# A change to a kernel

A Trainium2 kernel in raw Bass. Each change is traced through the code before it is run; then its result is given, and at the end why.

## The inputs

From the reference program:

~~~python
kernel_name = 'mk_xattn_seq_d1_seqx_r2_d48443'
_drawn_inputs = setup_inputs
def setup_inputs(seed: int=0):
    np.random.seed(seed)
    _w = jnp.asarray
    def _rec_inputs():
        import jax
        import jax.numpy as jnp
        _rk = jax.random.key(seed)
        x = -0.000125 + 0.9999 * jax.random.normal(jax.random.fold_in(_rk, 1), (16, 512, 512), jnp.float32)
        _lenS = 512 - jax.random.randint(jax.random.fold_in(_rk, 7), (16,), 0, max(1, 512 // 4) + 1, jnp.int32)
        _lenS2 = 120 - jax.random.randint(jax.random.fold_in(_rk, 8), (16,), 0, max(1, 120 // 4) + 1, jnp.int32)
        _ctx_512P = jax.random.normal(jax.random.fold_in(_rk, 11), (16, 16, 256), jnp.float32)
        _ctx_512c = jax.random.dirichlet(jax.random.fold_in(_rk, 511), 0.3 * jnp.ones((16,), jnp.float32), (16, 120))
        _ctx_512t = jnp.einsum('bsk,bkd->bsd', _ctx_512c, _ctx_512P)
        _ctx_512t = _ctx_512t * jax.lax.rsqrt(jnp.mean(jnp.square(_ctx_512t)) + 1e-12) * 0.953939
        ctx_512 = 0.000227908 + 0.99994 * (_ctx_512t + 0.3 * jax.random.normal(jax.random.fold_in(_rk, 611), (16, 120, 256), jnp.float32))
        return (x, ctx_512)
    x, ctx_512 = _rec_inputs()
    def _L0_xattn_setup():
        import jax, jax.numpy as jnp
        import numpy as np
        B, T, E = (8, 2048, 512)
        M, L = (128, 256)
        EPS = 1e-06
        key = jax.random.key(seed)
        ks = jax.random.split(key, 5)
        return {'emb': jax.random.normal(ks[0], (B, T, E), dtype=jnp.float32), 'latent': jax.random.normal(ks[1], (B, M, L), dtype=jnp.float32), 'Wq': jax.random.normal(ks[2], (E, E), dtype=jnp.float32) * (1.0 / np.sqrt(E)), 'bq': jnp.zeros((E,), dtype=jnp.float32), 'Wk': jax.random.normal(ks[3], (L, E), dtype=jnp.float32) * (1.0 / np.sqrt(L)), 'bk': jnp.zeros((E,), dtype=jnp.float32), 'Wv': jax.random.normal(ks[4], (L, E), dtype=jnp.float32) * (1.0 / np.sqrt(L)), 'bv': jnp.zeros((E,), dtype=jnp.float32), 'gamma': jnp.ones((E,), dtype=jnp.float32), 'beta': jnp.zeros((E,), dtype=jnp.float32)}
    _L0_xattn_all = _L0_xattn_setup()
    _L0_xattn_in = {k: v for k, v in _L0_xattn_all.items() if k in ('Wq', 'bq', 'Wk', 'bk', 'Wv', 'bv', 'gamma', 'beta')}
    del _L0_xattn_all
    return {'x': x, 'ctx_512': ctx_512, 'L0_xattn_Wq': _L0_xattn_in['Wq'], 'L0_xattn_bq': _L0_xattn_in['bq'], 'L0_xattn_Wk': _L0_xattn_in['Wk'], 'L0_xattn_bk': _L0_xattn_in['bk'], 'L0_xattn_Wv': _L0_xattn_in['Wv'], 'L0_xattn_bv': _L0_xattn_in['bv'], 'L0_xattn_gamma': _L0_xattn_in['gamma'], 'L0_xattn_beta': _L0_xattn_in['beta']}
def setup_inputs(seed=0):
    import zlib
    import numpy as np
    out = dict(_drawn_inputs(seed))
    spreads = {'L0_xattn_bq': (0.0, 0.8),
     'L0_xattn_bk': (0.0, 0.572),
     'L0_xattn_bv': (0.0, 0.306),
     'L0_xattn_gamma': (1.0, 0.2),
     'L0_xattn_beta': (0.0, 0.1)}
    factors = {}
    for name, (base, spread) in spreads.items():
        noise = np.random.default_rng([zlib.crc32(name.encode()), seed]).standard_normal(out[name].shape)
        drawn = base * np.exp(spread * noise) if base else spread * noise
        out[name] = jnp.asarray(drawn.astype(out[name].dtype))
    for name, factor in factors.items():
        out[name] = (out[name] * factor).astype(out[name].dtype)
    return out
~~~

## The kernel

This version passes the check below. Lines that stand in the diff are not repeated here, as marked.

~~~python
from contextlib import ExitStack
import concourse.bass as bass
# ... lines 3 to 8 stand in the diff
EPS = 1e-6
# ... lines 10 to 15 stand in the diff
    RJ = T // P
# ... lines 17 to 25 stand in the diff
        def bank(name, shape, dt=F32):
            return stack.enter_context(nc.psum_tensor(name, shape, dt))
        def sem(name):
            return stack.enter_context(nc.semaphore(name))
        ident = sb("ident", [P, P])
        wq_nat = sb("wq_nat", [P, EC, E])
        wk_nat = sb("wk_nat", [P, LC, E])
# ... lines 33 to 53 stand in the diff
        v_soft = sb("v_soft", [M, E])
        s_max = sb("s_max", [M, 1])
        s_neg = sb("s_neg", [M, 1])
        s_bias = sb("s_bias", [M, 1])
        s_sum = sb("s_sum", [M, 1])
        s_rec = sb("s_rec", [M, 1])
        stats = sb("stats", [P, RJ, 6])
        mean_var = sb("mean_var", [P, RJ, 2])
# ... lines 62 to 68 stand in the diff
        v_ps = bank("v_ps", [P, 512])
        g_ps = bank("g_ps", [P, 512])
        s_ps = bank("s_ps", [P, 512])
        pv_ps = [bank(f"pv_ps{i}", [P, 512]) for i in range(2)]
# ... lines 73 to 96 stand in the diff
        g_copied = sem("g_copied")
        scores_done = sem("scores_done")
        max_done = sem("max_done")
        neg_done = sem("neg_done")
        bias_done = sem("bias_done")
        probs_done = sem("probs_done")
        rec_done = sem("rec_done")
        v_soft_done = sem("v_soft_done")
        pv_done = sem("pv_done")
        y_done = sem("y_done")
        stats_done = sem("stats_done")
        aggr_done = sem("aggr_done")
        var_ready = sem("var_ready")
        rstd_done = sem("rstd_done")
        shift_done = sem("shift_done")
        norm_done = sem("norm_done")
        pool_gamma = sem("pool_gamma")
# ... lines 114 to 169 stand in the diff
            pe.wait_ge(wk_in, 16)
            for h, ps in enumerate((ctx_ps, v_ps)):
                for f in range(2 * h, 2 * h + 2):
                    for c in range(LC):
                        col = (f - 2 * h) * L + c * P
                        mm = pe.transpose(ps[:, col:col + P], wk_nat[:, c, f * P:(f + 1) * P], ident[:])
                mm.then_inc(wT_turned, 1)
            pe.wait_ge(wq_in, 16)
            qk_ps = (g_ps, s_ps)
            def turn_wq(f):
                if f >= 2:
                    pe.wait_ge(wT_copied, 2 + f - 1)
                for c in range(EC):
                    mm = pe.transpose(xT_ps[f % 2][:, c, :], wq_nat[:, c, f * P:(f + 1) * P], ident[:])
                mm.then_inc(wT_turned, 1)
            def multiply_qk(f):
                pe.wait_ge(wT_copied, 2 + f + 1)
                for c in range(LC):
                    mm = pe.matmul(qk_ps[c][:], wkT[:, f, c * P:(c + 1) * P], wqT[:, f, :],
                                   start=(f == 0), stop=(f == FC - 1))
                return mm
            turn_wq(0)
            turn_wq(1)
            multiply_qk(0)
            turn_wq(2)
            multiply_qk(1)
# ... lines 196 to 232 stand in the diff
                for j in range(RJ):
                    mm = pe.transpose(xT_ps[e % 2][:, j, :], xbuf[:, k, j, e * P:(e + 1) * P], ident[:])
                mm.then_inc(xT_turned, 1)
            def product(b, j):
                if is_in(b, 1, B) or j >= 2:
# ... lines 238 to 276 stand in the diff
            act.wait_ge(wT_turned, 2)
            act.activation(wkT[:, 2:4, :], v_ps[:].rearrange("p (f l) -> p f l", l=L), ACT.Copy)\
                .then_inc(wT_copied, 1)
            for f in range(FC):
# ... lines 281 to 345 stand in the diff
                            .then_inc(y_done, 1)
                        dve.wait_ge(y_done, RJ * (s - 1) + j + 1)
# ... lines 348 to 355 stand in the diff
                        if high == RJ:
                            dve.bn_aggr(mean_var[:, RJ - 1, :], stats[:, RJ - 1, :]).then_inc(aggr_done, 1)
                            dve.wait_ge(aggr_done, RJ * s)
                        dve.tensor_scalar(var_eps[:, low:high], mean_var[:, low:high, 1], EPS, None, ALU.add)\
# ... lines 360 to 388 stand in the diff
            pool.memset(ident[:], 0.0).then_inc(ident_set, 1)
            pool.wait_ge(ident_set, 1)
            pool.affine_select(out=ident[:], in_=ident[:], compare_op=ALU.not_equal, fill=1.0, base=0,
# ... lines 392 to 415 stand in the diff
def kernel(**inputs):
    import numpy as np
    import concourse.bacc as bacc
    from concourse.bass_utils import run_bass_kernel_spmd
    nc = bacc.Bacc("TRN2", target_bir_lowering=False, num_devices=1)
    arrays, args = {}, []
    for name in INPUTS:
        a = np.ascontiguousarray(inputs[name])
        arrays[f"in_{name}"] = a
        args.append(nc.dram_tensor(f"in_{name}", a.shape, mybir.dt.from_np(a.dtype), kind="ExternalInput").ap())
    out = nc.dram_tensor("out", arrays["in_x"].shape, F32, kind="ExternalOutput").ap()
    cross_attention(nc, *args, out)
    r = run_bass_kernel_spmd(nc, [arrays], core_ids=[0])
    return r.results[0]["out"]
~~~

## The check

Each version is built for the chip and then run in the instruction-level simulator with its race detector on. The run must end, and the outputs must be finite and agree with the reference within bounds. A version can fail by a data race, a semaphore race, a deadlock, NaN or inf, wrong values, a read of memory that it has not written, or a refusal by the build. The simulator fills memory that was never written with NaN and refuses most reads of bytes that still belong to an earlier tile.

## Change 1, to the kernel above

~~~diff
--- before.py
+++ after.py
@@ -3,6 +3,8 @@
 from concourse import mybir
 P = 128
 F32 = mybir.dt.float32
+F16 = mybir.dt.float16
+I32 = mybir.dt.int32
 ALU = mybir.AluOpType
 ACT = mybir.ActivationFunctionType
 AX = mybir.AxisListType
@@ -10,6 +12,13 @@
 RING = 4
 LOOP_FROM = 2
 POOL_J = 3
+TAIL_POOL_J = 1
+HIGH, LOW = 0, 1
+PASSES = ((HIGH, HIGH), (HIGH, LOW), (LOW, HIGH))
+EXPONENT_MASK = 0x7F800000
+SCALE_FIELD = 127 + 127 + 14
+BACK_FIELD = 14
+LEAST_BOUND = 2.0 ** -100
 def cross_attention(nc, x, ctx_in, Wq, bq, Wk, bk, Wv, bv, gamma, beta, out):
     B, T, E = x.shape
     _, M, L = ctx_in.shape
@@ -17,9 +26,10 @@
     EC = E // P
     FC = Wq.shape[1] // P
     LC = L // P
-    LOOP_TO = LOOP_FROM + (B - 1 - LOOP_FROM) // RING * RING
+    LOOP_TO = LOOP_FROM + (B - 2 - LOOP_FROM) // RING * RING
     SCALE = float(E) ** -0.5
     assert T == RJ * P and E == EC * P and L == LC * P and M <= P and EC * M + 1 <= 512
+    assert LC == 2 and FC == 4 and EC == 4 and B * L <= 2 * RJ * E
     with ExitStack() as stack:
         def sb(name, shape, dt=F32):
             return stack.enter_context(nc.sbuf_tensor(name, shape, dt))
@@ -33,21 +43,34 @@
         wqT = sb("wqT", [P, FC, E])
         wkT = sb("wkT", [P, FC, L])
         wv = sb("wv", [P, LC, E])
-        qkT = sb("qkT", [P, LC, E])
+        wv_part = sb("wv_part", [P, 2, LC, E], F16)
+        qk_part = sb("qk_part", [P, 2, LC, E], F16)
+        w_part = sb("w_part", [P, 2, LC], F16)
         bq_all = sb("bq_all", [P, E])
         bk_all = sb("bk_all", [P, E])
         bv_all = sb("bv_all", [P, E])
         gamma_all = sb("gamma_all", [P, E])
         beta_all = sb("beta_all", [P, E])
-        dot_junk = sb("dot_junk", [P, EC + LC + 1, E])
+        junk = sb("junk", [P, EC + LC + 1, E])
+        act_junk = sb("act_junk", [P, B * L], F16)
         u_col = sb("u_col", [P, EC])
         w_col = sb("w_col", [P, LC])
         d_col = sb("d_col", [P, 1])
+        own_bound = sb("own_bound", [P, 4])
+        max_bound = sb("max_bound", [P, 4])
+        bias_bound = sb("bias_bound", [P, 2])
+        bound = sb("bound", [P, 4])
+        field = sb("field", [P, 4])
+        scale = sb("scale", [P, 4])
+        back = sb("back", [P, 4])
+        back_g = sb("back_g", [P, 1])
+        back_v = sb("back_v", [P, 1])
         ctx_nat = sb("ctx_nat", [M, RING, L])
-        ctxT = sb("ctxT", [P, 2, LC, M])
+        ctxT = sb("ctxT", [P, 2, 2, LC, M], F16)
         xbuf = sb("xbuf", [P, RING, RJ, E])
+        obuf = sb("obuf", [P, 2, RJ, E])
         xT = sb("xT", [P, EC, T])
-        gT = sb("gT", [P, EC, M])
+        gT = sb("gT", [P, 2, EC, M])
         c_key = sb("c_key", [M, 2, 1])
         probs = sb("probs", [M, T])
         v_raw = sb("v_raw", [M, 2, E])
@@ -62,7 +85,7 @@
         var_eps = sb("var_eps", [P, RJ])
         neg_mean = sb("neg_mean", [P, RJ])
         minus_half = sb("minus_half", [P, RJ])
-        rstd = sb("rstd", [P, 2, RJ])
+        rstd = sb("rstd", [P, RJ])
         shift = sb("shift", [P, RJ])
         xT_ps = [bank(f"xT_ps{i}", [P, RJ, P]) for i in range(2)]
         ctx_ps = bank("ctx_ps", [P, 512])
@@ -73,24 +96,34 @@
         ctxT_v = ctx_ps[:, 0:LC * M].rearrange("p (c m) -> p c m", m=M)
         g_v = g_ps[:, 0:EC * M].rearrange("p (c m) -> p c m", m=M)
         ckey_v = g_ps[0:M, EC * M:EC * M + 1]
+        ctx_all = obuf[0:M].rearrange("m q j e -> m (q j e)")[:, 0:B * L]
         ident_set = sem("ident_set")
+        bound_cleared = sem("bound_cleared")
         wk_in = sem("wk_in")
         wq_in = sem("wq_in")
         wv_in = sem("wv_in")
+        ctx_all_in = sem("ctx_all_in")
         biases_in = sem("biases_in")
         ctx_loaded = [sem(f"ctx_loaded{k}") for k in range(RING)]
         x_in = [sem(f"x_in{k}") for k in range(RING)]
-        stored = [sem(f"stored{k}") for k in range(RING)]
+        obuf_free = [sem(f"obuf_free{q}") for q in range(2)]
         wT_turned = sem("wT_turned")
         wT_copied = sem("wT_copied")
         qk_done = sem("qk_done")
-        qk_copied = sem("qk_copied")
+        act_bounds = sem("act_bounds")
+        dve_bounds = sem("dve_bounds")
+        max_bounds = sem("max_bounds")
+        scales_step = sem("scales_step")
+        scales_done = sem("scales_done")
+        high_split = sem("high_split")
+        low_split = sem("low_split")
         dots_done = sem("dots_done")
         half_set = sem("half_set")
         xT_turned = sem("xT_turned")
         xT_copied = sem("xT_copied")
         ctx_turned = sem("ctx_turned")
-        ctx_copied = sem("ctx_copied")
+        ctx_high = sem("ctx_high")
+        ctx_low = sem("ctx_low")
         v_done = sem("v_done")
         v_copied = sem("v_copied")
         g_done = sem("g_done")
@@ -114,56 +147,64 @@
         pool_out = sem("pool_out")
         dve_gamma = sem("dve_gamma")
         dve_out = sem("dve_out")
-        def dma_count(b, k):
-            return 4 * b - 4 * k + 16
+        tail_out = [sem(f"tail_out{j}") for j in range(RJ)]
+        tail_stored = sem("tail_stored")
         def slots(eng, slot):
             for s in range(LOOP_FROM):
-                slot(s, s % RING)
+                slot(s, s % RING, s // RING)
             with eng.Fori(0, (LOOP_TO - LOOP_FROM) // RING) as turn:
-                for i in range(RING):
-                    slot(turn * RING + (LOOP_FROM + i), (LOOP_FROM + i) % RING)
-            for s in range(LOOP_TO, B + 1):
-                slot(s, s % RING)
+                for i in range(LOOP_FROM, LOOP_FROM + RING):
+                    slot(turn * RING + i, i % RING, turn + i // RING)
+            for s in range(LOOP_TO, B + 2):
+                slot(s, s % RING, s // RING)
         def is_in(s, low, high):
             return low <= s < high if isinstance(s, int) else True
+        def obuf_fills(k, r):
+            return 16 * (r * (RING // 2) + (k - 2) // 2 + 1)
+        def pool_share(s):
+            return TAIL_POOL_J if isinstance(s, int) and s == B + 1 else POOL_J
         block = stack.enter_context(nc.Block())
         @block.sync
         def _(sp):
-            sp.dma_start(wk_nat[:], Wk.rearrange("(c p) f -> p c f", p=P)).then_inc(wk_in, 16)
-            sp.dma_start(wq_nat[:], Wq.rearrange("(c p) f -> p c f", p=P)).then_inc(wq_in, 16)
             def load_x(b, k):
                 sp.dma_start(xbuf[:, k], x[bass.ds(b, 1)].rearrange("o (p j) e -> p (o j) e", j=RJ))\
                     .then_inc(x_in[k], 16)
             def load_ctx(b, k):
                 sp.dma_start(ctx_nat[:, k], ctx_in[bass.ds(b, 1)].rearrange("o m l -> m (o l)"))\
                     .then_inc(ctx_loaded[k], 16)
-            load_x(0, 0)
+            sp.dma_start(wk_nat[:], Wk.rearrange("(c p) f -> p c f", p=P)).then_inc(wk_in, 16)
+            sp.dma_start(wq_nat[:], Wq.rearrange("(c p) f -> p c f", p=P)).then_inc(wq_in, 16)
+            sp.dma_start(ctx_all.rearrange("m (b l) -> m b l", l=L), ctx_in.rearrange("b m l -> m b l"))\
+                .then_inc(ctx_all_in, 16)
             load_ctx(0, 0)
             sp.dma_start(wv[:], Wv.rearrange("(c p) e -> p c e", p=P)).then_inc(wv_in, 16)
             load_ctx(1, 1)
+            load_x(0, 0)
             load_x(1, 1)
-            def slot(s, k):
-                kn = (k + 2) % RING
+            def slot(s, k, r):
+                k2 = (k + 2) % RING
+                if is_in(s, 2, B - 2):
+                    sp.wait_ge(ctx_turned, s - 1)
+                if is_in(s, 0, B - 2):
+                    load_ctx(s + 2, k2)
+                if is_in(s, 2, B - 2):
+                    sp.wait_ge(norm_done, POOL_J * (s - 1))
+                    sp.wait_ge(dve_gamma, (RJ - POOL_J) * (s - 1))
+                if is_in(s, 0, B - 2):
+                    load_x(s + 2, k2)
                 if is_in(s, 2, B + 1):
                     sp.wait_ge(pool_out, s - 1)
                     sp.wait_ge(dve_out, s - 1)
                     sp.dma_start(out[bass.ds(s - 2, 1)].rearrange("o (p j) e -> p (o j) e", j=RJ),
-                                 xbuf[:, kn]).then_inc(stored[kn], 16)
-                if is_in(s, 2, B - 2):
-                    sp.wait_ge(ctx_turned, s - 1)
-                if is_in(s, 0, B - 2):
-                    load_ctx(s + 2, kn)
-                if is_in(s, 2, B - 2):
-                    sp.wait_ge(stored[kn], dma_count(s - 2, kn))
-                if is_in(s, 0, B - 2):
-                    load_x(s + 2, kn)
+                                 obuf[:, k % 2]).then_inc(obuf_free[k % 2], 16)
             slots(sp, slot)
-            k = (B - 1) % RING
-            sp.wait_ge(pool_out, B)
-            sp.wait_ge(dve_out, B)
-            sp.dma_start(out[B - 1].rearrange("(p j) e -> p j e", j=RJ), xbuf[:, k]).then_inc(stored[k], 16)
-            for b in range(B - RING, B):
-                sp.wait_ge(stored[b % RING], dma_count(b, b % RING))
+            for j in (*range(TAIL_POOL_J, RJ), *range(TAIL_POOL_J)):
+                sp.wait_ge(tail_out[j], 1)
+                sp.dma_start(out[B - 1].rearrange("(p j) e -> p j e", j=RJ)[:, j], obuf[:, (B - 1) % 2, j])\
+                    .then_inc(tail_stored, 16)
+            sp.wait_ge(obuf_free[0], 16 * (B // 2 + 1))
+            sp.wait_ge(obuf_free[1], 16 * (B // 2))
+            sp.wait_ge(tail_stored, 16 * RJ)
         @block.tensor
         def _(pe):
             pe.wait_ge(ident_set, 2)
@@ -196,37 +237,43 @@
             turn_wq(3)
             multiply_qk(2)
             multiply_qk(3).then_inc(qk_done, 1)
-            def turn_ctx(b, k):
+            def turn_ctx(b, k, r):
                 if is_in(b, 1, B):
-                    pe.wait_ge(ctx_copied, b)
-                pe.wait_ge(ctx_loaded[k], dma_count(b, k))
+                    pe.wait_ge(ctx_low, b)
+                pe.wait_ge(ctx_loaded[k], 16 * (r + 1))
                 for c in range(LC):
                     mm = pe.transpose(ctxT_v[:, c, :], ctx_nat[:, k, c * P:(c + 1) * P], ident[0:M, 0:M])
                 mm.then_inc(ctx_turned, 1)
-            def context(b, k):
-                pe.wait_ge(ctx_copied, b + 1)
+            def context_v(b, k):
+                pe.wait_ge(ctx_low, b + 1)
                 if is_in(b, 1, B):
                     pe.wait_ge(v_copied, b)
-                for c in range(LC):
-                    mm = pe.matmul(v_ps[0:M, :], ctxT[:, k % 2, c, :], wv[:, c, :],
-                                   start=(c == 0), stop=(c == LC - 1))
+                steps = [(c, *parts) for c in range(LC) for parts in PASSES]
+                for n, (c, of_ctx, of_w) in enumerate(steps):
+                    mm = pe.matmul(v_ps[0:M, :], ctxT[:, k % 2, of_ctx, c, :], wv_part[:, of_w, c, :],
+                                   start=(n == 0), stop=(n == len(steps) - 1))
                 mm.then_inc(v_done, 1)
-                if is_in(b, 1, B):
+            def context_g(b, k, half):
+                if half == 0 and is_in(b, 1, B):
                     pe.wait_ge(g_copied, b)
-                for e in range(EC):
-                    for c in range(LC):
-                        pe.matmul(g_v[:, e, :], qkT[:, c, e * P:(e + 1) * P], ctxT[:, k % 2, c, :],
-                                  start=(c == 0), stop=(c == LC - 1))
-                for c in range(LC):
-                    mm = pe.matmul(ckey_v, ctxT[:, k % 2, c, :], w_col[:, c:c + 1],
-                                   start=(c == 0), stop=(c == LC - 1))
-                mm.then_inc(g_done, 1)
+                steps = [(c, *parts) for c in range(LC) for parts in PASSES]
+                for e in range(half * EC // 2, (half + 1) * EC // 2):
+                    for n, (c, of_w, of_ctx) in enumerate(steps):
+                        pe.matmul(g_v[:, e, :], qk_part[:, of_w, c, e * P:(e + 1) * P],
+                                  ctxT[:, k % 2, of_ctx, c, :], start=(n == 0), stop=(n == len(steps) - 1))
+                if half == 1:
+                    for n, (c, of_ctx, of_w) in enumerate(steps):
+                        mm = pe.matmul(ckey_v, ctxT[:, k % 2, of_ctx, c, :], w_part[:, of_w, c:c + 1],
+                                       start=(n == 0), stop=(n == len(steps) - 1))
+                    mm.then_inc(g_done, 1)
             pe.wait_ge(wT_copied, 1)
-            turn_ctx(0, 0)
-            pe.wait_ge(wv_in, 16)
-            pe.wait_ge(qk_copied, 2)
-            pe.wait_ge(dots_done, EC + LC + 1)
-            context(0, 0)
+            turn_ctx(0, 0, 0)
+            turn_ctx(1, 1, 0)
+            pe.wait_ge(high_split, 3)
+            pe.wait_ge(low_split, 3)
+            context_v(0, 0)
+            context_g(0, 0, 0)
+            context_g(0, 0, 1)
             def turn_x(s, k, e):
                 if is_in(s, 1, B) or e >= 2:
                     pe.wait_ge(xT_copied, EC * s + e - 1)
@@ -238,39 +285,49 @@
                     pe.wait_ge(y_done, RJ * b + j - 1)
                 pe.matmul(pv_ps[j % 2][:], probs[:, j * P:(j + 1) * P], v_soft[:],
                           start=True, stop=True).then_inc(pv_done, 1)
-            def slot(s, k):
+            def slot(s, k, r):
                 main, last = is_in(s, 0, B), is_in(s, 1, B + 1)
+                more = is_in(s, 0, B - 1)
+                k1 = (k + 1) % RING
                 if main:
-                    pe.wait_ge(x_in[k], dma_count(s, k))
+                    pe.wait_ge(x_in[k], 16 * (r + 1))
                     turn_x(s, k, 0)
                     turn_x(s, k, 1)
+                if more:
+                    context_v(s + 1, k1)
+                if main:
+                    turn_x(s, k, 2)
+                    turn_x(s, k, 3)
                 if last:
                     pe.wait_ge(v_soft_done, s)
                     product(s - 1, 0)
-                if main:
-                    turn_x(s, k, 2)
+                if more:
+                    context_g(s + 1, k1, 0)
                 if last:
                     product(s - 1, 1)
-                if main:
-                    turn_x(s, k, 3)
+                if more:
+                    context_g(s + 1, k1, 1)
+                if is_in(s, 0, B - 2):
+                    turn_ctx(s + 2, (k + 2) % RING, r + (k + 2) // RING)
                 if last:
                     product(s - 1, 2)
                     product(s - 1, 3)
-                if is_in(s, 0, B - 1):
-                    turn_ctx(s + 1, (k + 1) % RING)
                 if main:
                     pe.wait_ge(g_copied, s + 1)
                     for e in range(EC):
                         pe.wait_ge(xT_copied, EC * s + e + 1)
-                        mm = pe.matmul(s_ps[0:M, :], gT[:, e, :], xT[:, e, :], start=(e == 0), stop=(e == EC - 1))
+                        mm = pe.matmul(s_ps[0:M, :], gT[:, k % 2, e, :], xT[:, e, :],
+                                       start=(e == 0), stop=(e == EC - 1))
                     mm.then_inc(scores_done, 1)
-                if is_in(s, 0, B - 1):
-                    context(s + 1, (k + 1) % RING)
             slots(pe, slot)
         @block.scalar
         def _(act):
             for row, to in ((bk, bk_all), (bq, bq_all), (bv, bv_all), (gamma, gamma_all), (beta, beta_all)):
                 act.dma_start(to[:], row.partition_broadcast(P)).then_inc(biases_in, 16)
+            act.wait_ge(bound_cleared, 1)
+            act.wait_ge(wk_in, 16)
+            act.activation(act_junk[:, 0:LC * E].rearrange("p (c e) -> p c e", e=E), wk_nat[:], ACT.Abs,
+                           accum_out=own_bound[:, 1:2]).then_inc(act_bounds, 1)
             act.wait_ge(wT_turned, 1)
             act.activation(wkT[:, 0:2, :], ctx_ps[:].rearrange("p (f l) -> p f l", l=L), ACT.Copy)\
                 .then_inc(wT_copied, 1)
@@ -281,65 +338,162 @@
                 act.wait_ge(wT_turned, 3 + f)
                 act.activation(wqT[:, f, :].rearrange("p (c q) -> p c q", q=P), xT_ps[f % 2][:], ACT.Copy)\
                     .then_inc(wT_copied, 1)
+            act.wait_ge(act_bounds, 1)
+            act.wait_ge(ctx_all_in, 16)
+            act.activation(act_junk[0:M, :], ctx_all, ACT.Abs, accum_out=own_bound[0:M, 0:1]).then_inc(act_bounds, 1)
+            act.wait_ge(scales_done, 1)
             act.wait_ge(qk_done, 1)
-            act.activation(qkT[:, 0, :], g_ps[:], ACT.Copy).then_inc(qk_copied, 1)
-            act.activation(qkT[:, 1, :], s_ps[:], ACT.Copy).then_inc(qk_copied, 1)
-            def copy_ctx(b, k):
+            act.activation(qk_part[:, HIGH, 0, :], g_ps[:], ACT.Copy, scale=scale[:, 1:2]).then_inc(high_split, 1)
+            act.activation(qk_part[:, HIGH, 1, :], s_ps[:], ACT.Copy, scale=scale[:, 1:2]).then_inc(high_split, 1)
+            def ctx_to_high(b, k):
                 act.wait_ge(ctx_turned, b + 1)
-                act.activation(ctxT[:, k % 2], ctxT_v, ACT.Copy).then_inc(ctx_copied, 1)
-            copy_ctx(0, 0)
-            def slot(s, k):
+                if is_in(b, 2, B):
+                    act.wait_ge(g_done, b - 1)
+                act.activation(ctxT[:, k % 2, HIGH], ctxT_v, ACT.Copy, scale=scale[:, 0:1]).then_inc(ctx_high, 1)
+            ctx_to_high(0, 0)
+            act.activation(wv_part[:, HIGH], wv[:], ACT.Copy, scale=scale[:, 2:3]).then_inc(high_split, 1)
+            ctx_to_high(1, 1)
+            def slot(s, k, r):
+                kn = (k - 2) % RING
+                def copy_xT(e):
+                    act.wait_ge(xT_turned, EC * s + e + 1)
+                    act.activation(xT[:, e, :].rearrange("p (j q) -> p j q", q=P), xT_ps[e % 2][:], ACT.Copy)\
+                        .then_inc(xT_copied, 1)
                 if is_in(s, 0, B):
-                    for e in range(EC):
-                        act.wait_ge(xT_turned, EC * s + e + 1)
-                        act.activation(xT[:, e, :].rearrange("p (j q) -> p j q", q=P), xT_ps[e % 2][:], ACT.Copy)\
-                            .then_inc(xT_copied, 1)
-                if is_in(s, 0, B - 1):
-                    copy_ctx(s + 1, (k + 1) % RING)
-                if is_in(s, 0, B):
-                    act.wait_ge(bias_done, s + 1)
+                    copy_xT(0)
+                if is_in(s, 1, B + 1):
+                    act.wait_ge(bias_done, s)
                     act.activation(probs[:], s_ps[0:M, :], ACT.Exp, bias=s_bias[:], scale=SCALE,
                                    accum_out=s_sum[:]).then_inc(probs_done, 1)
-                    act.wait_ge(rec_done, s + 1)
-                    act.wait_ge(v_copied, s + 1)
-                    act.activation(v_soft[:], v_raw[:, k % 2], ACT.Copy, scale=s_rec[:]).then_inc(v_soft_done, 1)
+                if is_in(s, 0, B):
+                    copy_xT(1)
                 if is_in(s, 1, B + 1):
-                    kb = (k - 1) % RING
-                    act.wait_ge(shift_done, s)
-                    for j in range(POOL_J):
-                        act.activation(xbuf[:, kb, j, :], xbuf[:, kb, j, :], ACT.Identity,
-                                       bias=shift[:, j:j + 1], scale=rstd[:, kb % 2, j:j + 1]).then_inc(norm_done, 1)
+                    act.wait_ge(rec_done, s)
+                    act.wait_ge(v_copied, s)
+                    act.activation(v_soft[:], v_raw[:, (k + 1) % 2], ACT.Copy, scale=s_rec[:]).then_inc(v_soft_done, 1)
+                if is_in(s, 0, B):
+                    copy_xT(2)
+                    copy_xT(3)
+                if is_in(s, 2, B + 2):
+                    act.wait_ge(shift_done, s - 1)
+                    act.wait_ge(obuf_free[k % 2], obuf_fills(k, r))
+                    for j in range(pool_share(s)):
+                        act.activation(obuf[:, k % 2, j, :], xbuf[:, kn, j, :], ACT.Identity,
+                                       bias=shift[:, j:j + 1], scale=rstd[:, j:j + 1]).then_inc(norm_done, 1)
+                if is_in(s, 0, B - 2):
+                    ctx_to_high(s + 2, k + 2)
             slots(act, slot)
         @block.vector
         def _(dve):
             dve.memset(minus_half[:], -0.5).then_inc(half_set, 1)
+            dve.memset(own_bound[:], 0.0).then_inc(bound_cleared, 1)
             dve.wait_ge(biases_in, 5 * 16)
             dve.wait_ge(wk_in, 16)
             for c in range(LC):
-                dve.scalar_tensor_tensor(dot_junk[:, c], wk_nat[:, c], 1.0, bq_all[:], ALU.mult, ALU.mult,
+                dve.scalar_tensor_tensor(junk[:, c], wk_nat[:, c], 1.0, bq_all[:], ALU.mult, ALU.mult,
                                          accum_out=w_col[:, c:c + 1]).then_inc(dots_done, 1)
-            dve.scalar_tensor_tensor(dot_junk[:, LC], bk_all[:], 1.0, bq_all[:], ALU.mult, ALU.mult,
+            dve.wait_ge(wq_in, 16)
+            dve.wait_ge(bound_cleared, 1)
+            dve.tensor_reduce(own_bound[:, 2:3], wq_nat[:].rearrange("p c e -> p (c e)"), AX.X, ALU.max,
+                              apply_absolute_value=True).then_inc(dve_bounds, 1)
+            dve.tensor_reduce(bias_bound[:, 0:1], bq_all[:], AX.X, ALU.max, apply_absolute_value=True)\
+                .then_inc(dve_bounds, 1)
+            dve.tensor_reduce(bias_bound[:, 1:2], bv_all[:], AX.X, ALU.max, apply_absolute_value=True)\
+                .then_inc(dve_bounds, 1)
+            for c in range(EC):
+                dve.scalar_tensor_tensor(junk[:, LC + c], wq_nat[:, c], 1.0, bk_all[:], ALU.mult, ALU.mult,
+                                         accum_out=u_col[:, c:c + 1]).then_inc(dots_done, 1)
+            dve.scalar_tensor_tensor(junk[:, LC + EC], bk_all[:], 1.0, bq_all[:], ALU.mult, ALU.mult,
                                      accum_out=d_col[:]).then_inc(dots_done, 1)
-            dve.wait_ge(wq_in, 16)
-            for c in range(EC):
-                dve.scalar_tensor_tensor(dot_junk[:, LC + 1 + c], wq_nat[:, c], 1.0, bk_all[:], ALU.mult, ALU.mult,
-                                         accum_out=u_col[:, c:c + 1]).then_inc(dots_done, 1)
+            dve.wait_ge(wv_in, 16)
+            dve.tensor_reduce(own_bound[:, 3:4], wv[:].rearrange("p c e -> p (c e)"), AX.X, ALU.max,
+                              apply_absolute_value=True).then_inc(dve_bounds, 1)
+            step = 0
+            def scales(instruction):
+                nonlocal step
+                step += 1
+                instruction.then_inc(scales_step, 1)
+                dve.wait_ge(scales_step, step)
+            def exact_scales(low, high):
+                scales(dve.tensor_scalar(bound[:, low:high], bound[:, low:high], LEAST_BOUND, None, ALU.max))
+                scales(dve.tensor_scalar(field[:, low:high].bitcast(I32), bound[:, low:high].bitcast(I32),
+                                         EXPONENT_MASK, None, ALU.bitwise_and))
+                scales(dve.tensor_scalar(scale[:, low:high].bitcast(I32), field[:, low:high].bitcast(I32),
+                                         -1.0, float(SCALE_FIELD << 23), ALU.mult, ALU.add))
+                scales(dve.tensor_scalar(back[:, low:high].bitcast(I32), field[:, low:high].bitcast(I32),
+                                         float(BACK_FIELD << 23), None, ALU.subtract))
+            dve.wait_ge(max_bounds, 1)
+            scales(dve.tensor_copy(bound[:, 0:1], max_bound[:, 0:1]))
+            scales(dve.tensor_tensor(bound[:, 1:2], max_bound[:, 2:3], bias_bound[:, 0:1], ALU.max))
+            scales(dve.tensor_tensor(bound[:, 1:2], bound[:, 1:2], max_bound[:, 1:2], ALU.mult))
+            scales(dve.tensor_copy(bound[:, 2:3], max_bound[:, 3:4]))
+            exact_scales(0, 3)
+            scales(dve.tensor_tensor(back_g[:], back[:, 0:1], back[:, 1:2], ALU.mult))
+            dve.tensor_tensor(back_v[:], back[:, 0:1], back[:, 2:3], ALU.mult).then_inc(scales_done, 1)
+            dve.wait_ge(scales_done, 1)
             dve.wait_ge(dots_done, EC + LC + 1)
-            def context(b, k):
+            def low_part(out_, in_, by, high, n):
+                dve.wait_ge(high_split, n)
+                dve.scalar_tensor_tensor(out_, in_, by, high, ALU.mult, ALU.subtract).then_inc(low_split, 1)
+            scales(dve.tensor_scalar(w_part[:, HIGH], w_col[:], scale[:, 1:2], None, ALU.mult))
+            dve.scalar_tensor_tensor(w_part[:, LOW], w_col[:], scale[:, 1:2], w_part[:, HIGH],
+                                     ALU.mult, ALU.subtract)
+            low_part(qk_part[:, LOW, 0, :], g_ps[:], scale[:, 1:2], qk_part[:, HIGH, 0, :], 1)
+            low_part(qk_part[:, LOW, 1, :], s_ps[:], scale[:, 1:2], qk_part[:, HIGH, 1, :], 2)
+            def ctx_to_low(b, k):
+                dve.wait_ge(ctx_high, b + 1)
+                dve.scalar_tensor_tensor(ctxT[:, k % 2, LOW], ctxT_v, scale[:, 0:1], ctxT[:, k % 2, HIGH],
+                                         ALU.mult, ALU.subtract).then_inc(ctx_low, 1)
+            ctx_to_low(0, 0)
+            low_part(wv_part[:, LOW], wv[:], scale[:, 2:3], wv_part[:, HIGH], 3)
+            ctx_to_low(1, 1)
+            def copy_v(b, k):
                 dve.wait_ge(v_done, b + 1)
                 if is_in(b, 2, B):
                     dve.wait_ge(v_soft_done, b - 1)
-                dve.tensor_tensor(v_raw[:, k % 2], v_ps[0:M, :], bv_all[0:M, :], ALU.add).then_inc(v_copied, 1)
+                dve.scalar_tensor_tensor(v_raw[:, k % 2], v_ps[0:M, :], back_v[0:M, :], bv_all[0:M, :],
+                                         ALU.mult, ALU.add).then_inc(v_copied, 1)
+            def copy_g(b, k):
                 dve.wait_ge(g_done, b + 1)
-                if is_in(b, 2, B):
-                    dve.wait_ge(bias_done, b - 1)
-                dve.tensor_scalar(c_key[:, k % 2], ckey_v, d_col[0:M, :], None, ALU.add)
-                dve.tensor_tensor(gT[:], g_v, u_col[:].unsqueeze(2).broadcast_to([P, EC, M]), ALU.add)\
-                    .then_inc(g_copied, 1)
-            context(0, 0)
-            def slot(s, k):
-                kb = (k - 1) % RING
-                if is_in(s, 1, B + 1):
+                dve.tensor_scalar(c_key[:, k % 2], ckey_v, back_g[0:M, :], d_col[0:M, :], ALU.mult, ALU.add)
+                dve.scalar_tensor_tensor(gT[:, k % 2], g_v, back_g[:], u_col[:].unsqueeze(2).broadcast_to([P, EC, M]),
+                                         ALU.mult, ALU.add).then_inc(g_copied, 1)
+            copy_v(0, 0)
+            copy_g(0, 0)
+            def slot(s, k, r):
+                kb, kn = (k - 1) % RING, (k - 2) % RING
+                softmax, finish = is_in(s, 1, B + 1), is_in(s, 2, B + 2)
+                groups = range(pool_share(s), RJ)
+                if softmax:
+                    dve.wait_ge(scores_done, s)
+                    dve.tensor_reduce(s_max[:], s_ps[0:M, :], AX.X, ALU.max).then_inc(max_done, 1)
+                    dve.wait_ge(max_done, s)
+                    dve.tensor_scalar(s_neg[:], s_max[:], c_key[:, (k + 1) % 2], -SCALE, ALU.add, ALU.mult)\
+                        .then_inc(neg_done, 1)
+                    dve.wait_ge(neg_done, s)
+                    dve.tensor_scalar(s_bias[:], c_key[:, (k + 1) % 2], SCALE, s_neg[:], ALU.mult, ALU.add)\
+                        .then_inc(bias_done, 1)
+                if finish:
+                    dve.wait_ge(rstd_done, s - 1)
+                    dve.wait_ge(obuf_free[k % 2], obuf_fills(k, r))
+                    for j in groups:
+                        dve.scalar_tensor_tensor(obuf[:, k % 2, j, :], xbuf[:, kn, j, :], neg_mean[:, j:j + 1],
+                                                 gamma_all[:], ALU.add, ALU.mult).then_inc(dve_gamma, 1)
+                if softmax:
+                    dve.wait_ge(probs_done, s)
+                    dve.reciprocal(s_rec[:], s_sum[:]).then_inc(rec_done, 1)
+                if finish:
+                    for j in groups:
+                        dve.wait_ge(dve_gamma, (RJ - POOL_J) * (s - 2) + j - groups[0] + 1)
+                        last = dve.scalar_tensor_tensor(obuf[:, k % 2, j, :], obuf[:, k % 2, j, :],
+                                                        rstd[:, j:j + 1], beta_all[:], ALU.mult, ALU.add)
+                        if not is_in(s, 2, B + 1):
+                            last.then_inc(tail_out[j], 1)
+                    if is_in(s, 2, B + 1):
+                        last.then_inc(dve_out, 1)
+                if is_in(s, 0, B - 1):
+                    copy_v(s + 1, k + 1)
+                if softmax:
                     for j in range(RJ):
                         dve.wait_ge(pv_done, RJ * (s - 1) + j + 1)
                         dve.tensor_tensor(xbuf[:, kb, j, :], pv_ps[j % 2][:], xbuf[:, kb, j, :], ALU.add)\
@@ -348,8 +502,8 @@
                         dve.bn_stats(stats[:, j, :], xbuf[:, kb, j, :]).then_inc(stats_done, 1)
                         if j:
                             dve.bn_aggr(mean_var[:, j - 1, :], stats[:, j - 1, :]).then_inc(aggr_done, 1)
-                    if is_in(s, 2, B + 1):
-                        dve.wait_ge(shift_done, s - 1)
+                        if j == 1 and is_in(s, 0, B - 1):
+                            copy_g(s + 1, k + 1)
                     dve.wait_ge(stats_done, RJ * s)
                     dve.wait_ge(aggr_done, RJ * s - 1)
                     for low, high in ((0, RJ - 1), (RJ - 1, RJ)):
@@ -360,29 +514,10 @@
                             .then_inc(var_ready, 1)
                         dve.tensor_scalar(neg_mean[:, low:high], mean_var[:, low:high, 0], -1.0, None, ALU.mult)\
                             .then_inc(var_ready, 1)
-                if is_in(s, 0, B):
-                    dve.wait_ge(scores_done, s + 1)
-                    dve.tensor_reduce(s_max[:], s_ps[0:M, :], AX.X, ALU.max).then_inc(max_done, 1)
-                    dve.wait_ge(max_done, s + 1)
-                    dve.tensor_scalar(s_neg[:], s_max[:], c_key[:, k % 2], -SCALE, ALU.add, ALU.mult)\
-                        .then_inc(neg_done, 1)
-                    dve.wait_ge(neg_done, s + 1)
-                    dve.tensor_scalar(s_bias[:], c_key[:, k % 2], SCALE, s_neg[:], ALU.mult, ALU.add)\
-                        .then_inc(bias_done, 1)
-                    dve.wait_ge(probs_done, s + 1)
-                    dve.reciprocal(s_rec[:], s_sum[:]).then_inc(rec_done, 1)
-                if is_in(s, 1, B + 1):
-                    dve.wait_ge(rstd_done, s)
-                    for j in range(POOL_J, RJ):
-                        dve.scalar_tensor_tensor(xbuf[:, kb, j, :], xbuf[:, kb, j, :], neg_mean[:, j:j + 1],
-                                                 gamma_all[:], ALU.add, ALU.mult).then_inc(dve_gamma, 1)
-                    dve.wait_ge(dve_gamma, (RJ - POOL_J) * s)
-                    for j in range(POOL_J, RJ):
-                        last = dve.scalar_tensor_tensor(xbuf[:, kb, j, :], xbuf[:, kb, j, :],
-                                                        rstd[:, kb % 2, j:j + 1], beta_all[:], ALU.mult, ALU.add)
-                    last.then_inc(dve_out, 1)
-                if is_in(s, 0, B - 1):
-                    context(s + 1, (k + 1) % RING)
+                elif is_in(s, 0, B - 1):
+                    copy_g(s + 1, k + 1)
+                if is_in(s, 0, B - 2):
+                    ctx_to_low(s + 2, k + 2)
             slots(dve, slot)
         @block.gpsimd
         def _(pool):
@@ -392,24 +527,34 @@
                                pattern=[[-1, P]], channel_multiplier=1).then_inc(ident_set, 1)
             pool.wait_ge(half_set, 1)
             pool.wait_ge(biases_in, 5 * 16)
-            def slot(s, k):
-                if not is_in(s, 1, B + 1):
-                    return
-                kb = (k - 1) % RING
-                pool.wait_ge(var_ready, 4 * s)
-                if is_in(s, 2, B + 1):
-                    pool.wait_ge(norm_done, POOL_J * (s - 1))
-                pool.tensor_tensor(rstd[:, kb % 2], var_eps[:], minus_half[:], ALU.pow).then_inc(rstd_done, 1)
-                pool.wait_ge(rstd_done, s)
-                pool.tensor_tensor(shift[:], neg_mean[:], rstd[:, kb % 2], ALU.mult).then_inc(shift_done, 1)
-                for j in range(POOL_J):
-                    pool.wait_ge(norm_done, POOL_J * (s - 1) + j + 1)
-                    pool.tensor_tensor(xbuf[:, kb, j, :], xbuf[:, kb, j, :], gamma_all[:], ALU.mult)\
-                        .then_inc(pool_gamma, 1)
-                pool.wait_ge(pool_gamma, POOL_J * s)
-                pool.tensor_tensor(xbuf[:, kb, 0:POOL_J, :], xbuf[:, kb, 0:POOL_J, :],
-                                   beta_all[:].unsqueeze(1).broadcast_to([P, POOL_J, E]), ALU.add)\
-                    .then_inc(pool_out, 1)
+            pool.wait_ge(act_bounds, 2)
+            pool.wait_ge(dve_bounds, 4)
+            pool.partition_all_reduce(max_bound[:], own_bound[:], P, bass.bass_isa.ReduceOp.max).then_inc(max_bounds, 1)
+            for q in range(2):
+                pool.sem_inc(obuf_free[q], 16)
+            def slot(s, k, r):
+                share = pool_share(s)
+                if is_in(s, 2, B + 2):
+                    for j in range(share):
+                        pool.wait_ge(norm_done, POOL_J * (s - 2) + j + 1)
+                        pool.tensor_tensor(obuf[:, k % 2, j, :], obuf[:, k % 2, j, :], gamma_all[:], ALU.mult)\
+                            .then_inc(pool_gamma, 1)
+                    pool.wait_ge(pool_gamma, POOL_J * (s - 2) + share)
+                    if share == POOL_J:
+                        pool.tensor_tensor(obuf[:, k % 2, 0:share, :], obuf[:, k % 2, 0:share, :],
+                                           beta_all[:].unsqueeze(1).broadcast_to([P, share, E]), ALU.add)\
+                            .then_inc(pool_out, 1)
+                    else:
+                        for j in range(share):
+                            pool.tensor_tensor(obuf[:, k % 2, j, :], obuf[:, k % 2, j, :], beta_all[:], ALU.add)\
+                                .then_inc(tail_out[j], 1)
+                if is_in(s, 1, B + 1):
+                    pool.wait_ge(var_ready, 4 * s)
+                    if is_in(s, 2, B + 1):
+                        pool.wait_ge(dve_out, s - 1)
+                    pool.tensor_tensor(rstd[:], var_eps[:], minus_half[:], ALU.pow).then_inc(rstd_done, 1)
+                    pool.wait_ge(rstd_done, s)
+                    pool.tensor_tensor(shift[:], neg_mean[:], rstd[:], ALU.mult).then_inc(shift_done, 1)
             slots(pool, slot)
 INPUTS = ["x", "ctx_512", "L0_xattn_Wq", "L0_xattn_bq", "L0_xattn_Wk", "L0_xattn_bk", "L0_xattn_Wv",
           "L0_xattn_bv", "L0_xattn_gamma", "L0_xattn_beta"]
~~~

### Trace

1. The hunks in order.
 - Constants: F16, I32, TAIL_POOL_J, PASSES and the exponent fields. LOOP_TO is built on B - 2.
 - Buffers: fp16 parts (`wv_part`, `qk_part`, `w_part`, `ctxT`), bound and scale tiles, `obuf`, a doubled `gT`, and a single `rstd`.
 - `ctx_all` aliases `obuf`.
 - Semaphores: `obuf_free`, `high_split`, `low_split`, `ctx_high`, `ctx_low`, `tail_out` and the bounds and scales group.
 - SP: loads no longer wait for stores, and outputs leave from `obuf`.
 - PE: three fp16 passes, with context one slot ahead.
 - ACT: Abs sums, the high parts, exp one slot later, and norm two slots later.
 - DVE: scales, low parts and a reordered slot. `shift_done` is no longer waited on.
 - Pool: all-reduce, `sem_inc`, gamma and beta on `obuf`, then rstd and shift.

2. Loop bounds. B=16 gives LOOP_TO = 2 + 12//4*4 = 14. Slots 0 and 1 are static, 2..13 run as three turns, and 14..17 are static. In the loop `is_in` returns True. The tightest ranges there are (2, B-2) = 2..13 and (0, B-2), and both hold. `turn + i//RING` equals s//4: turn 0, i=5 gives s=5, r=1. All of these agree.

3. `obuf_free`. `obuf_fills(k, r)`: s=2 gives 16, s=3 gives 16, s=4 (k=0, r=1) gives 16*(2-1+1)=32, and s=17 (k=1, r=4) gives 128. The Pool's `sem_inc` gives the first 16. Stores in slots 2,4..16 give bank 0 a total of 144, and stores 3..15 give bank 1 a total of 128. Could the DMA meet the first wait? The first store waits for `pool_out` 1 and `dve_out` 1, which follow that wait, so it cannot. The alias `ctx_all` (4096 floats, exactly `obuf`) is read by ACT before `act_bounds` 2. The Pool waits for that before `sem_inc`, so the alias is closed.

4. Scales. The bound's exponent field f lies in 27..254. The scale field is (268-f)<<23, a multiple of 2^23 exact in fp32 and below 2^31. Scaled bounds are below 2^15, so fp16 does not overflow. Each dependent DVE step waits on `scales_step`. `bias_bound[:, 0:1]` is covered through `dve_bounds` 4, the Pool and `max_bounds`. `wv`, read by ACT without its own wait, is covered by DVE's `wv_in` wait and then `scales_done`. The context bound is a sum, about 2^11. Typical values scale to about 8 and leave a low part near 2^-8, still well resolved. The values hold.

5. Prologue cycle? PE `turn_ctx(1, 1, 0)` waits for `ctx_low` 1. DVE gives it after `ctx_high` 1 and `low_part` 2, and neither needs a later PE instruction. ACT's `wv` high part comes before its wait for `ctx_turned` 2, and DVE's third `low_part` needs only `high_split` 3. No cycle. `g_ps` and `s_ps` are read by ACT and then DVE, one bank at a time, behind `high_split`. PE rewrites `g_ps` after `low_split` 3.

6. Middle slot s=5 for deadlock. `context_v(6)` needs `ctx_low` 7 and `v_copied` 6, both from DVE slot 4. `turn_x(5,3)` needs `xT_copied` 22, ACT's second copy, after exp of batch 4. That exp needs `bias_done` 5, from `scores_done` 5 in PE slot 4. DVE at j=1 runs `copy_g(6)`, needing `g_done` 7. PE issues half 1 before product 2, so no cycle. `gT[:, 0]` was last read by scores of batch 4, already covered by `scores_done` 5. `s_ps` is rewritten after `v_soft_done` 5, hence after exp.

7. `ctxT`, `v_raw`, `xbuf`. `ctx_to_high(7)` waits for `g_done` 6, so batch 5 has finished with the half. `copy_v(6)` waits for `v_soft_done` 5. `load_x(7)` waits for `norm_done` 12 and `dve_gamma` 4, the last reads of batch 3. All are closed by those counts.

8. Small statistics tiles. In slot s the Pool runs `pool.tensor_tensor(rstd[:], ...).then_inc(rstd_done, 1)`, waits for it, then runs `pool.tensor_tensor(shift[:], neg_mean[:], rstd[:], ALU.mult).then_inc(shift_done, 1)`, which reads `neg_mean`. In slot s+1 DVE rewrites `neg_mean` twice. The lines that guarded this, `if is_in(s, 2, B + 1): dve.wait_ge(shift_done, s - 1)`, are gone. Does something else cover the read?
 DVE slot 2 waits for `rstd_done` 1. That signals the instruction before shift, so it covers `var_eps` only.
 `obuf_free[0]` 16 was posted before slot 0.

9. The other DVE waits in slot 2 before the write, apart from those on DVE's own `max_done`, `neg_done` and `dve_gamma`, followed backwards:
 - `scores_done` 2 comes from PE slot 1, and nothing there waits for shift.
 - `probs_done` 2 and `v_soft_done` 2 are ACT slot 2 instructions placed before `act.wait_ge(shift_done, s - 1)`. ACT slot 1 has no norm.
 - `v_done` 3 and `g_done` 3 need `ctx_low` 3, from the end of DVE slot 1, whose `ctx_high` 3 is from ACT slot 1.
 - `pv_done` 5..8 need `v_soft_done` 2, `xT_copied` 10, and PE's passage through `turn_ctx(4)`, hence SP's `load_ctx(4)`. That load waits for `ctx_turned` 1 and sits before SP's slot-2 wait on `pool_out`.
 - `y_done`, `stats_done` and `aggr_done` are DVE's own.
 None leads to `shift_done` 1.

10. The same at s=5. `ctx_loaded` for batch 7 follows SP slot 4, whose `pool_out` 3 comes from Pool slot 4 ahead of that slot's rstd and shift. `obuf_free[1]` 32 follows the slot 3 store. ACT's slot 4 norm waited for `shift_done` 3, not 4. So the Pool's fourth shift and DVE's slot 5 `neg_mean` writes remain unordered. Each engine has its own stream, and the Trainium skill's architecture page says they synchronize only through semaphores. The read normally ends well before the write, so values would probably come out right, but the order is not enforced.

11. Remaining places. `shift` and `rstd` are rewritten after all `norm_done` counts and after `dve_out` s-1. The tail counts are 46 for `norm_done` and 16..18 for `dve_gamma`, which match `TAIL_POOL_J` = 1. SBUF use totals about 142 KiB. `sem_inc` and `partition_all_reduce` are builder calls whose limits the printed lines do not show.

12. Weighing. The deadlock, count and numeric checks close. The open item is `neg_mean`: a Pool read for shift against the next slot's DVE write, first met in slot 2, with no wait on any path. A detector that follows semaphore order should report a data race. If it only judges actual overlap in time, the version could pass. The forecast is a data race on `neg_mean`.

Verdict before the run: it fails with a data race (chance of passing: 17 in 100).

### Result

The version failed with a data race.

~~~text
RaceCondition: Single-core race (core 0)
WRITE(neg_mean) without proper synchronization with prior op READ(neg_mean) which is Pool instruction #12, but this WRITE is only synchronized with Pool instructions through #11.
Prior Instruction I-1791 :  PL TensorTensor wait:S[rstd_done]>=1 out=[dt.float32@shift_set:[[4, 128], [1, 4]]] in=[dt.float32@neg_mean_set:[[4, 128], [1, 4]], dt.float32@rstd_set:[[4, 128], [1, 4]]] op=AluOpType.mult  update:S[shift_done]++1
Current Instruction I-1432 : DVE TensorScalarPtr out=[dt.float32@neg_mean_set:[[4, 128], [1, 3]]] in=[dt.float32@mean_var_set:[[8, 128], [2, 3]], -1] op0=AluOpType.mult reverse0=False op1=AluOpType.bypass reverse1=False apply_transpose=False is_tensor_scalar_addr=False is_scalar_tensor_tensor=False is_tensor_tensor_scan=False negate_second_output=False  update:S[var_ready]++1
~~~

## Trying a fix

Steps 8 to 10 found this fault. Pool #12 is the `shift` product reading `neg_mean`; the unordered write is DVE's `low:high` 0:3 one. Pool #11 supplies only `rstd_done`. DVE needs `shift_done` s-1 before rewriting; the wait returns there.

~~~diff
--- before.py
+++ after.py
@@ -505,4 +505,6 @@
                         if j == 1 and is_in(s, 0, B - 1):
                             copy_g(s + 1, k + 1)
+                    if is_in(s, 2, B + 1):
+                        dve.wait_ge(shift_done, s - 1)
                     dve.wait_ge(stats_done, RJ * s)
                     dve.wait_ge(aggr_done, RJ * s - 1)
~~~

The wait orders both `neg_mean` writes of slot s after the Pool read of slot s-1. That read needs only `var_ready` 4*(s-1), `dve_out` s-2 and earlier norms, all issued before DVE reaches the wait, so no cycle appears. Slots 2 to 16 ask for counts 1 to 15 of the 16 posted. No space is added. The remaining risk is a later race or a numeric miss that the early stop hid. Chance of passing: 85 in 100.

The patched version passed the check.

The run confirms the cure in the simulator; the patched version was not run on a chip. The wait is a real order on the completed Pool read, and the change keeps its form. The wait stands slightly earlier than the first `neg_mean` write: it also holds the `stats_done` and `aggr_done` waits and the first `var_eps` add, which do not touch `neg_mean`. The forecast's "needs only" leaves out `rstd_done` s-1 and the earlier `pool_gamma` count, which the Pool supplies itself.

## Why change 1 failed

The deciding rule is in the architecture page of the Trainium skill: order between engines comes only from semaphores, so a reader is covered only by a wait on its own completion or on an event ordered after that completion. Before the change, the wait on `shift_done` protected these writes. On a chip, a late Pool read could take the next batch's mean and spoil `shift`. Much DVE work lies between, so wrong values are likely rare (not run).

The trace in hindsight. Step 8 found the removed wait and step 9 showed that no other path covers the read. Step 9 has false counts: "`v_done` 3 and `g_done` 3 need `ctx_low` 3, from the end of DVE slot 1". DVE slot 2 calls `copy_v(3, ...)` and `copy_g(3, ...)`, which wait for `v_done` 4 and `g_done` 4. They need `ctx_low` 4 from DVE slot 1 and `ctx_high` 4 from ACT slot 1. The conclusion stands, since ACT slot 1 never waits for `shift_done`.

The result settles step 12's doubt whether the detector needs overlap in time: it reports missing order. The patched version's pass also supports the closures on deadlock, counts and values in the simulator.

To carry over. When a reordering drops a semaphore wait, list every tile which that wait protected and check that each reader's completion, or an event ordered after it, is still awaited; an increment on the instruction just before the reader does not cover it.
